# A change to a kernel

A Trainium2 kernel in Tile for eight cores. Each change is traced through the code before it is run; then its result is given, and at the end why.

## The inputs

From the reference program:

~~~python
kernel_name = 'mk_macaron_d1_jaxref_r4_257eb4'
_drawn_inputs = setup_float32
def setup_float32(seed: int=0):
    np.random.seed(seed)
    _w = jnp.asarray
    def _L0_attn_setup():
        import jax, jax.numpy as jnp
        import numpy as np
        MASK_VAL = -1000000000.0
        D_MODEL = 256
        N_HEADS = 16
        key = jax.random.key(0)
        ks = jax.random.split(key, 7)
        b, n, d = (2, 512, D_MODEL)
        def xavier(k, shape):
            fan_in, fan_out = (shape[1], shape[0])
            lim = float(np.sqrt(6.0 / (fan_in + fan_out)))
            return jax.random.uniform(k, shape, jnp.float32, -lim, lim)
        return {'x': jax.random.normal(ks[0], (b, n, d), jnp.float32), 'Wq': xavier(ks[1], (d, d)), 'bq': jnp.zeros((d,), jnp.float32), 'Wkv': xavier(ks[2], (2 * d, d)), 'bkv': jnp.zeros((2 * d,), jnp.float32), 'Wo': xavier(ks[3], (d, d)), 'bo': jnp.zeros((d,), jnp.float32)}
    _L0_attn_in = _L0_attn_setup()
    def _L0_ffn_setup():
        import jax, jax.numpy as jnp
        import numpy as np
        CAPACITY_FACTOR = 1.25
        key = jax.random.key(0)
        ks = jax.random.split(key, 6)
        B, S, H, E = (4, 1024, 256, 8)
        scale = 1.0 / np.sqrt(H)
        return {'tokens': jax.random.normal(ks[0], (B, S, H), dtype=jnp.float32), 'gate_w': jax.random.normal(ks[1], (E, H), dtype=jnp.float32) * scale, 'w1': jax.random.normal(ks[2], (E, H, H), dtype=jnp.float32) * scale, 'b1': jax.random.normal(ks[3], (E, H), dtype=jnp.float32) * 0.01, 'w2': jax.random.normal(ks[4], (E, H, H), dtype=jnp.float32) * scale, 'b2': jax.random.normal(ks[5], (E, H), dtype=jnp.float32) * 0.01}
    _L0_ffn_in = _L0_ffn_setup()
    _d = {'L0_attn_x': _L0_attn_in['x'], 'L0_attn_Wq': _L0_attn_in['Wq'], 'L0_attn_bq': _L0_attn_in['bq'], 'L0_attn_Wkv': _L0_attn_in['Wkv'], 'L0_attn_bkv': _L0_attn_in['bkv'], 'L0_attn_Wo': _L0_attn_in['Wo'], 'L0_attn_bo': _L0_attn_in['bo'], 'L0_ffn_gate_w': _L0_ffn_in['gate_w'], 'L0_ffn_w1': _L0_ffn_in['w1'], 'L0_ffn_b1': _L0_ffn_in['b1'], 'L0_ffn_w2': _L0_ffn_in['w2'], 'L0_ffn_b2': _L0_ffn_in['b2']}
    _x0 = _d['L0_attn_x']
    _d['L0_attn_x'] = jax.random.normal(jax.random.fold_in(jax.random.key(0), 1), (8, 1024, 256), dtype=_x0.dtype)
    del _x0
    return _d
def setup_float32(seed=0):
    import zlib
    import numpy as np
    out = dict(_drawn_inputs(seed))
    spreads = {'L0_attn_bq': (0.0, 0.8), 'L0_attn_bkv': (0.0, 0.1), 'L0_attn_bo': (0.0, 0.1)}
    factors = {}
    for name, (base, spread) in spreads.items():
        noise = np.random.default_rng([zlib.crc32(name.encode()), seed]).standard_normal(out[name].shape)
        drawn = base * np.exp(spread * noise) if base else spread * noise
        out[name] = jnp.asarray(drawn.astype(out[name].dtype))
    for name, factor in factors.items():
        out[name] = (out[name] * factor).astype(out[name].dtype)
    return out
def setup_inputs():
    return {k: jnp.asarray(v).astype(jnp.bfloat16) for k, v in setup_float32(0).items()}
~~~

## The kernel

This version passes the check below. Parts that the changes do not touch are left out, as marked.

~~~python
from concourse import mybir, bass
from concourse.masks import make_identity
BF = mybir.dt.bfloat16
F32 = mybir.dt.float32
I32 = mybir.dt.int32
AF = mybir.ActivationFunctionType
ALU = mybir.AluOpType
AX = mybir.AxisListType
RANKS = [list(range(8))]
EPS = 1e-5
CAP = 1280.0
def input_shard_spec():
# ... lines 13 to 15 left out
CHUNKS = [[0, 1], [2, 3], [4, 5], [6, 7]]
CH = {t: (c, i) for c, ts in enumerate(CHUNKS) for i, t in enumerate(ts)}
def load_all(k):
    nc, c = k.nc, k.const
    ins = k.ins
    k.xs = [c.tile([128, len(ts), 256], BF, name=f"xs{i}") for i, ts in enumerate(CHUNKS)]
    k.wq = c.tile([128, 2, 256], BF, name="wq")
    k.wk = c.tile([128, 2, 256], BF, name="wk")
    k.wv = c.tile([128, 2, 256], BF, name="wv")
    k.wo = c.tile([128, 2, 256], BF, name="wo")
    k.gate = c.tile([8, 256], BF, name="gate")
    k.brow = c.tile([1, 4, 256], BF, name="brow")
    warm = c.tile([1, 2], F32, name="warm")
    nc.vector.memset(warm[:], 0.0)
    k.wkv_in = ins["L0_attn_Wkv"][:, :].rearrange("(o p) i -> p o i", p=128)
    nc.scalar.dma_start(out=k.wq[:], in_=ins["L0_attn_Wq"][:, :].rearrange("(o p) i -> p o i", p=128))
    load_x(k, 0)
    nc.sync.dma_start(out=k.wk[:], in_=k.wkv_in[:, 0:2])
    nc.scalar.dma_start(out=k.brow[:, 0, :], in_=ins["L0_attn_bq"][None, :])
    nc.sync.dma_start(out=k.brow[:, 1:3, :], in_=ins["L0_attn_bkv"][None, :].rearrange("o (a d) -> o a d", a=2))
# ... lines 36 to 55 stand in the diff
    nc.vector.memset(k.zer[:], 0.0)
    k.ident = c.tile([128, 128], BF, name="ident")
    make_identity(nc, k.ident[:])
    k.hsel = c.tile([128, 8], BF, name="hsel")
    nc.gpsimd.memset(k.hsel[:], 1.0)
    nc.gpsimd.affine_select(out=k.hsel[:], in_=k.hsel[:], compare_op=ALU.is_ge, fill=0.0, base=0, pattern=[[-16, 8]], channel_multiplier=1)
    nc.gpsimd.affine_select(out=k.hsel[:], in_=k.hsel[:], compare_op=ALU.is_ge, fill=0.0, base=15, pattern=[[16, 8]], channel_multiplier=-1)
    k.mhalf = c.tile([128, 2], F32, name="mhalf")
    nc.vector.memset(k.mhalf[:], -0.5)
# ... lines 65 to 67 left out
    nc.vector.memset(k.fail[:], 0.0)
    k.cm1 = c.tile([128, 8], F32, name="cm1")
    k.cm2 = c.tile([128, 8], F32, name="cm2")
    nc.vector.memset(k.cm1[:], 0.0)
    nc.vector.memset(k.cm2[:], 0.0)
    k.rstd = {}
    k.l1s = c.tile([128, 8, 8], F32, name="l1s")
    for n, w in (("wqT", 256), ("wkT", 256), ("wvT", 256), ("woT", 264), ("wgl", 8)):
# ... lines 76 to 94 stand in the diff
def block_mask(k):
    nc, c = k.nc, k.const
    k.bm = c.tile([128, 8, 128], BF, name="bm")
    nc.vector.tensor_copy(k.bm[:], k.hsel[:].unsqueeze(2).to_broadcast([128, 8, 128]))
def named(k, shape, name):
# ... lines 100 to 107 stand in the diff
    return k.pS.tile(list(shape), dtype, name="S", tag="S")
def weights_T(k, src, dst, ps, eng="act"):
    nc = k.nc
    for db in range(2):
        for ob in range(2):
            nc.tensor.transpose(ps[:, db * 256 + ob * 128: db * 256 + ob * 128 + 128], src[:, ob, db * 128:db * 128 + 128], k.ident[:])
    (nc.scalar.copy if eng == "act" else nc.vector.tensor_copy)(dst[:].rearrange("p d o -> p (d o)"), ps[:, 0:512])
def weights_rest(k):
    nc, c = k.nc, k.const
    gf = c.tile([8, 256], F32, name="gf")
    gm = c.tile([8, 1], F32, name="gm")
    nc.vector.tensor_reduce(out=gm[:], in_=k.gate[:], op=ALU.add, axis=AX.X)
    nc.vector.tensor_scalar(out=gm[:], in0=gm[:], scalar1=1.0 / 256.0, scalar2=None, op0=ALU.mult)
    nc.vector.tensor_scalar(out=gf[:], in0=k.gate[:], scalar1=gm[:, 0:1], scalar2=None, op0=ALU.subtract)
# ... lines 122 to 128 stand in the diff
    k.gT = c.tile([128, 2, 2, 8], BF, name="gT")
# ... lines 130 to 136 stand in the diff
                                k.wo[:, ob, fb * 128:fb * 128 + 128], k.ident[:])
# ... lines 138 to 144 stand in the diff
            for i in range(2):
                nc.tensor.matmul(pw[:, fb * 8:fb * 8 + 8], k.wo[:, ob, fb * 128:fb * 128 + 128], k.gT[:, i, ob, :],
                                 start=(n == 0), stop=(n == 3))
                n += 1
    for i in range(2):
        for b in range(2):
            nc.tensor.matmul(pw[:, 16 + i * 2 + b:17 + i * 2 + b], k.brow[:, 2 + i, b * 128:b * 128 + 128], k.ones[0:1, 0:1],
                             start=True, stop=True)
    wgf = c.tile([128, 2, 8], F32, name="wgf")
    bcol = k.bcol = c.tile([128, 4], BF, name="bcol")
    nc.vector.tensor_copy(wgf[:].rearrange("p a e -> p (a e)"), pw[:, 0:16])
    nc.vector.tensor_copy(bcol[:], pw[:, 16:20])
    nc.vector.tensor_copy(k.woT[:, :, 256:264], wgf[:])
    nc.vector.tensor_sub(k.wgl[:], wgf[:], k.woT[:, :, 256:264])
# ... lines 159 to 165 stand in the diff
    nc.tensor.matmul(pc[0:1, 256:264], bcol[:, 2:3], k.gT[:, 1, 0, :], start=False, stop=False)
    nc.tensor.matmul(pc[0:1, 256:264], bcol[:, 3:4], k.gT[:, 1, 1, :], start=False, stop=False)
    for fb in range(2):
        nc.tensor.matmul(pc[0:1, 256:264], bcol[:, fb:fb + 1], k.wgl[:, fb, :], start=False, stop=False)
        nc.tensor.matmul(pc[0:1, 0:264], bcol[:, fb:fb + 1], k.woT[:, fb, :], start=False, stop=(fb == 1))
    cf = c.tile([1, 264], F32, name="cf")
    k.crow = c.tile([1, 2, 264], BF, name="crow")
    nc.vector.tensor_copy(cf[:], pc[0:1, 0:264])
    nc.vector.tensor_copy(k.crow[:, 0, :], cf[:])
# ... lines 175 to 181 stand in the diff
    nc.vector.tensor_copy(k.cb[:], pb[:, 0:264])
def ln_stats(k, c):
    nc, w = k.nc, k.work
    n = len(CHUNKS[c])
    xs = k.xs[c]
    mv = k.const.tile([128, n, 2], F32, name=f"mv{c}")
    ve = k.const.tile([128, n], F32, name=f"ve{c}")
    st = w.tile([128, n, 6], F32, name="st")
    for t in range(n):
        nc.vector.bn_stats(out=st[:, t, :], in_=xs[:, t, :])
    for t in range(n):
        nc.vector.bn_aggr(out=mv[:, t, :], in_=st[:, t, :])
    nc.vector.tensor_scalar(out=ve[:], in0=mv[:, :, 1], scalar1=EPS, scalar2=None, op0=ALU.add)
    rstd = k.const.tile([128, n], F32, name=f"rstd{c}")
# ... lines 196 to 198 left out
def ln_apply(k, c, eng=None):
    n = len(CHUNKS[c])
    xs, mv = k.xs[c], k.mv[c]
    xn = k.const.tile([128, n, 256], BF, name=f"xn{c}")
    for t in range(n):
        (eng or k.nc.vector).tensor_scalar(out=xn[:, t, :], in0=xs[:, t, :], scalar1=mv[:, t, 0:1], scalar2=k.rstd[c][:, t:t + 1],
                                           op0=ALU.subtract, op1=ALU.mult)
    k.xn[c] = xn
def xn_transpose_mm(k, c, px):
    n = len(CHUNKS[c])
    for t in range(n):
        for db in range(2):
            k.nc.tensor.transpose(px[:, db * 128 * n + t * 128:db * 128 * n + t * 128 + 128], k.xn[c][:, t, db * 128:db * 128 + 128], k.ident[:])
def xn_copy(k, c, px):
    n = len(CHUNKS[c])
    xT = k.const.tile([128, 2, 128 * n], BF, name=f"xT{c}")
    k.nc.vector.tensor_copy(xT[:], px[:, 0:256 * n].rearrange("p (d n) -> p d n", d=2))
    k.xT[c] = xT
def xn_transpose(k, c, px):
    xn_transpose_mm(k, c, px)
    xn_copy(k, c, px)
def qk_bias(k, c, which, ps):
    m = 128 * len(CHUNKS[c])
    for g in range(2):
        k.nc.tensor.matmul(ps[:, g * m:g * m + m], k.brow[:, which, 128 * g:128 * g + 128], k.ones[0:1, 0:m],
                           start=(g == 0), stop=False, skip_group_check=True)
def qk_mm(k, c, which, ps, bias=False):
    m = 128 * len(CHUNKS[c])
    wT = (k.wqT, k.wkT)[which]
    for g in range(2):
        for db in range(2):
            k.nc.tensor.matmul(ps[:, g * m:g * m + m], wT[:, db, 128 * g:128 * g + 128], k.xT[c][:, db, :], start=(not bias and db == 0),
                               stop=(db == 1), skip_group_check=True)
def bias_cols(k, ps):
    for i in range(4):
        k.nc.tensor.matmul(ps[:, i:i + 1], k.brow[:, i // 2, 128 * (i % 2):128 * (i % 2) + 128], k.ones[0:1, 0:1], start=True, stop=True)
    k.bqk = k.const.tile([128, 4], F32, name="bqk")
    k.nc.vector.tensor_copy(k.bqk[:], ps[:, 0:4])
def qk_evac(k, c, which, ps, act=False):
    m = 128 * len(CHUNKS[c])
    dst = named(k, [128, 2, m], f"{'qk'[which]}T{c}")
    (k.qT, k.kT)[which][c] = dst
    src = ps[:, 0:2 * m].rearrange("p (g n) -> p g n", g=2)
    if act:
        k.nc.scalar.copy(dst[:], src)
    else:
        k.nc.vector.tensor_tensor(out=dst[:], in0=src, in1=k.bqk[:, 2 * which:2 * which + 2].unsqueeze(2).to_broadcast([128, 2, m]), op=ALU.add)
def qk_part(k, c, which, ps):
    qk_mm(k, c, which, ps)
    qk_evac(k, c, which, ps)
def qb_piece(k, t, g, eng):
    c, i = CH[t]
    qb = named(k, [128, 2, 8, 128], f"qB{t}")
    eng.tensor_tensor(out=qb[:, g], in0=k.qT[c][:, g, 128 * i:128 * i + 128].unsqueeze(1).to_broadcast([128, 8, 128]),
                      in1=k.bm[:], op=ALU.mult)
    k.qB[t] = qb
def make_qb(k, t, mask, engs):
    c, i = CH[t]
    qb = named(k, [128, 2, 8, 128], f"qB{t}")
    for g in range(2):
# ... lines 259 to 292 stand in the diff
    for t in range(len(ts)):
        m = 0
        for db in range(2):
            for i in range(2):
# ... lines 297 to 309 stand in the diff
def make_sets():
    sets = []
    for t in range(8):
        kinds = [("full", kt) for kt in range(t)]
        kinds.insert(max(t - 1, 0) if t > 1 else t, ("diag", t))
        if t == 7:
            sets += [(t, kind, g, kt) for g in range(2) for kind, kt in kinds]
        else:
            sets += [(t, kind, g, kt) for kind, kt in kinds for g in range(2)]
    return sets
def scores_mm(k, t, kind, g, kt, S=None):
    nc = k.nc
    if S is None:
        S = psS(k)
    c, i = CH[kt]
    ks = k.kT[c][:, g, 128 * i:128 * i + 128]
    if kind == "full":
# ... lines 327 to 380 stand in the diff
        acc = k.acc.pop(t) if 1 in gs else k.acc[t]
    a, b = 8 * gs[0], 8 * gs[-1] + 8
    av = acc[:, 0:272].rearrange("p (h j) -> p h j", h=16)
    rs = w.tile([128, 16], F32, name="rs")
    nc.vector.reciprocal(rs[:, a:b], av[:, a:b, 16])
    on = named(k, [128, 256], f"on{t}")
    nc.vector.tensor_tensor(out=on[:, 16 * a:16 * b].rearrange("p (h j) -> p h j", j=16), in0=av[:, a:b, 0:16],
                            in1=rs[:, a:b].unsqueeze(2).to_broadcast([128, b - a, 16]), op=ALU.mult)
    k.on[t] = on
# ... lines 390 to 401 left out
def norm_scale(k, c, ps, one):
# ... lines 403 to 405 left out
    s = k.const.tile([128, 1], F32, name=f"scale{c}")
    nc.vector.tensor_scalar(out=s[:], in0=ps[:, 64:65], scalar1=0.0, scalar2=one, op0=ALU.is_le, op1=ALU.mult)
    return s
def scale_q(k, c, ps):
    s = norm_scale(k, c, ps, 1.0)
    k.nc.vector.tensor_scalar(out=k.qT[c][:], in0=k.qT[c][:], scalar1=s[:, 0:1], scalar2=None, op0=ALU.mult)
def squares(k, c):
    sq = k.work.tile([128, 2, 2, 256], BF, name="sq")
    for which, src in enumerate((k.qT[c], k.kT[c])):
        k.nc.vector.tensor_tensor(out=sq[:, which], in0=src[:], in1=src[:], op=ALU.mult)
    return sq
def flag_exchange(k):
    nc, w, cc = k.nc, k.work, k.cc
    cat = w.tile([128, 16], BF, name="cat")
    anyf = w.tile([128, 1], F32, name="anyf")
    nc.vector.tensor_reduce(out=anyf[:], in_=k.fail[:], op=ALU.max, axis=AX.X)
# ... lines 422 to 428 stand in the diff
    inc = cc.remote_dma_broadcast_einops(k.call[:], mine[:], remote_sem=cc.sems[8], repeat="R p f -> S p R f")
    cc.wait_inc(cc.sems[8], inc, acquire=[k.call[:]])
def flag_value(k):
    nc, w = k.nc, k.work
    k.tot = k.const.tile([1, 16], F32, name="tot")
    k.le = k.const.tile([1, 2, 8], I32, name="le")
    k.fi = k.const.tile([1, 4], I32, name="fi")
    nc.vector.tensor_reduce(out=k.tot[:], in_=k.call[0:1].rearrange("p r e -> p e r"), op=ALU.add, axis=AX.X)
# ... lines 437 to 440 left out
def slow_path(k):
    nc, tc, ins = k.nc, k.tc, k.ins
    with tc.sbuf_pool(name="sc", bufs=1) as sc, tc.sbuf_pool(name="sw", bufs=2) as sw:
        k.sc, k.sw = sc, sw
        k.identf = sc.tile([128, 128], F32, name="identf")
        nc.vector.tensor_copy(k.identf[:], k.ident[:])
        k.negm = sc.tile([128, 128], F32, name="negm")
        nc.gpsimd.memset(k.negm[:], 0.0)
        nc.gpsimd.affine_select(out=k.negm[:], in_=k.negm[:], compare_op=ALU.is_ge, fill=-4e9, base=0, pattern=[[-1, 128]],
# ... lines 450 to 452 left out
        for t in range(8):
            nc.vector.tensor_copy(x0[:, t, :], k.xo[t][:, 0:256])
        hard = nc.values_load(k.fi[0:1, 1:2], min_val=0, max_val=1)
        with tc.If(hard > 0):
            for t in range(8):
                c, i = CH[t]
                nc.vector.tensor_copy(x0[:, t, :], k.xs[c][:, i, :])
# ... lines 460 to 464 left out
        with tc.collective(replica_groups=RANKS, shared_outs=[b[:] for b in k.ball], sems=8) as cc:
            for t in range(8):
                ball = k.ball[t]
                inc = cc.remote_dma_broadcast_einops(ball[:], xf[:, 256 * t:256 * t + 256], remote_sem=cc.sems[t],
                                                     repeat="R p f -> S p R f")
                cc.wait_inc(cc.sems[t], inc, acquire=[ball[:]])
                nc.sync.dma_start(out=k.out[:, t * 128:t * 128 + 128, :].rearrange("r p d -> p r d"), in_=ball[:])
def slow_weights(k):
    nc, sc, sw, ins = k.nc, k.sc, k.sw, k.ins
    pg = psA(k, (128, 1024), BF)
    for db in range(2):
        nc.tensor.transpose(pg[:, 8 * db:8 * db + 8], k.gate[:, db * 128:db * 128 + 128], k.ident[0:8, 0:8])
    k.gTf = sc.tile([128, 2, 8], F32, name="gTf")
    nc.vector.tensor_copy(k.gTf[:].rearrange("p a e -> p (a e)"), pg[:, 0:16])
    b1 = sc.tile([8, 256], BF, name="b1")
    nc.sync.dma_start(out=b1[:], in_=ins["L0_ffn_b1"][:, :])
    pb = psA(k, (128, 1024), BF)
    for fb in range(2):
# ... lines 483 to 491 left out
        ps = psA(k, (128, 1024), BF)
# ... lines 493 to 497 left out
def slow_ln(k, x, name, f32):
# ... lines 499 to 501 left out
    for t in range(8):
        st = sw.tile([128, 6], F32, name="sst")
# ... lines 504 to 511 left out
        ps = psA(k)
        for db in range(2):
            nc.tensor.transpose(ps[:, db * 128:db * 128 + 128], xn[:, db * 128:db * 128 + 128], k.identf[:])
        src = ps[:, 0:256].rearrange("p (d n) -> p d n", d=2)
# ... lines 516 to 519 left out
def slow_moe(k, x, layer):
# ... lines 521 to 525 left out
    for t in range(8):
        ps = psA(k)
        for db in range(2):
            nc.tensor.matmul(ps[:, 0:8], xTf[:, db, t * 128:t * 128 + 128], k.gTf[:, db, :], start=(db == 0), stop=(db == 1))
        lg = sw.tile([128, 8], F32, name="slg")
        m8 = sw.tile([128, 8], F32, name="sm8")
# ... lines 532 to 546 left out
    ps = psA(k)
# ... lines 548 to 551 left out
    with tc.collective(replica_groups=RANKS, shared_outs=[every[:]], sems=1) as cc:
        inc = cc.remote_dma_broadcast_einops(every[:], mine[:], remote_sem=cc.sems[0], repeat="R p f -> S p R f")
        cc.wait_inc(cc.sems[0], inc, acquire=[every[:]])
    keep = sc.tile([128, 8], F32, name=f"keep{layer}")
    nc.vector.tensor_reduce(out=keep[:], in_=every[:].rearrange("p r e -> p e r"), op=ALU.add, axis=AX.X)
    nc.vector.tensor_scalar(out=keep[:], in0=keep[:], scalar1=CAP, scalar2=None, op0=ALU.is_le)
    nc.vector.tensor_tensor(out=pr[:], in0=pr[:], in1=keep[:].unsqueeze(1).to_broadcast([128, 8, 8]), op=ALU.mult)
    kept = sc.tile([1, 8], I32, name=f"kept{layer}")
    nc.vector.tensor_copy(kept[:], keep[0:1, :])
    for e in range(8):
        on = nc.values_load(kept[0:1, e:e + 1], min_val=0, max_val=1)
        with tc.If(on > 0):
            slow_expert(k, x, xTb, pr, e)
def slow_expert(k, x, xTb, pr, e):
# ... lines 566 to 568 left out
    nc.sync.dma_start(out=b2[:], in_=k.ins["L0_ffn_b2"][e:e + 1, :])
    for half in range(2):
        hT = sw.tile([128, 2, 512], BF, name="hT")
        for fb in range(2):
            ps = psA(k)
            for db in range(2):
                nc.tensor.matmul(ps[:], wT[:, 0, db, fb * 128:fb * 128 + 128], xTb[:, db, half * 512:half * 512 + 512],
                                 start=(db == 0), stop=(db == 1))
            hb = sw.tile([128, 512], F32, name="hb")
            u = sw.tile([128, 512], F32, name="hu")
            nc.vector.tensor_scalar(out=hb[:], in0=ps[:], scalar1=k.b1T[:, fb, e:e + 1], scalar2=None, op0=ALU.add)
            nc.vector.tensor_scalar(out=u[:], in0=hb[:], scalar1=-1.0, scalar2=80.0, op0=ALU.mult, op1=ALU.min)
            nc.scalar.activation(u[:], u[:], AF.Exp)
            nc.vector.tensor_scalar(out=u[:], in0=u[:], scalar1=1.0, scalar2=None, op0=ALU.add)
            nc.vector.reciprocal(u[:], u[:])
            nc.vector.tensor_tensor(out=hT[:, fb, :], in0=hb[:], in1=u[:], op=ALU.mult)
        for i in range(4):
            t = 4 * half + i
            ps = psA(k)
            nc.tensor.matmul(ps[:, 0:256], k.ones[0:1, 0:128], b2[:], start=True, stop=False)
            for fb in range(2):
                nc.tensor.matmul(ps[:, 0:256], hT[:, fb, i * 128:i * 128 + 128], wT[:, 1, fb, :], start=False, stop=(fb == 1))
            nc.vector.scalar_tensor_tensor(out=x[:, t, :], in0=ps[:, 0:256], scalar=pr[:, t, e:e + 1], in1=x[:, t, :],
                                           op0=ALU.mult, op1=ALU.add)
def slow_attention(k, x):
    nc, sc, sw = k.nc, k.sc, k.sw
    xTb, _ = slow_ln(k, x, "a", False)
    for c, ts in enumerate(CHUNKS):
        k.xT[c] = xTb[:, :, 128 * ts[0]:128 * ts[-1] + 128]
        qk_part(k, c, 0, psA(k))
        qk_part(k, c, 1, psA(k))
# ... lines 600 to 606 stand in the diff
        for h in range(16):
            g, j = h // 8, h % 8
            S = psS(k)[:].rearrange("p b n -> p (b n)")
            for c, ts in enumerate(CHUNKS):
                if ts[0] > t:
                    break
                a, b = 128 * ts[0], 128 * min(ts[-1], t) + 128
                nc.tensor.matmul(S[:, a:b], k.qB[t][:, g, j, :], k.kT[c][:, g, 0:b - a], start=True, stop=True)
            sb = sw.tile([128, 1024], F32, name="sb")
            if t:
                nc.vector.tensor_copy(sb[:, 0:n - 128], S[:, 0:n - 128])
            nc.vector.tensor_tensor(out=sb[:, n - 128:n], in0=S[:, n - 128:n], in1=k.negm[:], op=ALU.add)
            m = sw.tile([128, 2], F32, name="smax")
            nc.vector.tensor_reduce(out=m[:, 0:1], in_=sb[:, 0:n], op=ALU.max, axis=AX.X)
            nc.vector.tensor_scalar(out=m[:, 1:2], in0=m[:, 0:1], scalar1=-0.25, scalar2=None, op0=ALU.mult)
            P = sw.tile([128, 1024], BF, name="sP")
            nc.scalar.activation(P[:, 0:n], sb[:, 0:n], AF.Exp, bias=m[:, 1:2], scale=0.25)
            pt = psA(k, (128, 1024), BF)
            for kt in range(t + 1):
                nc.tensor.transpose(pt[:, kt * 128:kt * 128 + 128], P[:, kt * 128:kt * 128 + 128], k.ident[:])
            pT = sw.tile([128, 1024], BF, name="sPT")
            nc.vector.tensor_copy(pT[:, 0:n], pt[:, 0:n])
            for kt in range(t + 1):
                c, i = CH[kt]
                nc.tensor.matmul(acc[:, 17 * h:17 * h + 17], pT[:, kt * 128:kt * 128 + 128], k.v[c][:, i, h, :],
# ... lines 632 to 638 stand in the diff
        nc.vector.tensor_tensor(out=x[:, t, :], in0=pj[:, 0:256], in1=x[:, t, :], op=ALU.add)
        nc.vector.tensor_tensor(out=x[:, t, :], in0=k.cb[:, 0:256], in1=x[:, t, :], op=ALU.add)
def residual(k, t):
    c, i = CH[t]
# ... lines 643 to 673 stand in the diff
    nc.vector.max(out=m8[:], in_=lg[:])
# ... lines 675 to 690 stand in the diff
    ln_apply(k, 0)
    ln_stats(k, 1)
# ... lines 693 to 699 stand in the diff
    qk_mm(k, 0, 0, q0, bias=True)
    qk_mm(k, 0, 1, k0, bias=True)
    ln_apply(k, 1)
    x1 = SB()
    xn_transpose_mm(k, 1, x1)
    qk_evac(k, 0, 0, q0, act=True)
    sq0 = k.work.tile([128, 2, 2, 256], BF, name="sq")
    nc.scalar.activation(sq0[:, 1].rearrange("p g n -> p (g n)"), k0[:], AF.Square)
    nc.vector.tensor_tensor(out=sq0[:, 0], in0=k.qT[0][:], in1=k.qT[0][:], op=ALU.mult)
    qk_evac(k, 0, 1, k0, act=True)
    qb_piece(k, 0, 0, V)
    qb_piece(k, 1, 1, G)
    v_consts(k)
    nps = psS(k)
    bias_cols(k, nps[:, 1, :])
    nps = nps[:, 0, :]
    keep_warm(k, nps, 3)
    norm_mm(k, 0, sq0, nps)
    S = psS(k)
    keep_warm(k, S[:, 0, :], 1)
    scores_mm(k, *k.sets[0], S)
    xn_copy(k, 1, x1)
    s = norm_scale(k, 0, nps, 0.25)
# ... lines 723 to 740 stand in the diff
    scale_q(k, 1, nps)
    qb_piece(k, 2, 0, V)
    qb_piece(k, 2, 1, V)
# ... lines 744 to 830 stand in the diff
    k.nc, k.tc, k.ins, k.out = nc, tc, ins, outs[0]
    k.names, k.xo, k.mv, k.vz, k.pend = {}, {}, {}, {}, {}
# ... lines 833 to 844 stand in the diff
            flag = flag_value(k)
        with tc.If(flag > 0):
            slow_path(k)
~~~

## The check

Each version is built for the chip and then run in the instruction-level simulator with its race detector on. The run must end, and the outputs must be finite and agree with the reference within bounds. A version can fail by a data race, a semaphore race, a deadlock, NaN or inf, wrong values, a read of memory that it has not written, or a refusal by the build. The simulator fills memory that was never written with NaN and refuses most reads of bytes that still belong to an earlier tile. Tile gives a tile its slot at its first write; tiles of one tag take their slots in the order in which the code first writes them, while other ready work may be reordered; a deadlock over slots is found when the kernel is built.

## Change 1, to the kernel above

~~~diff
--- before.py
+++ after.py
@@ -36,20 +36,14 @@
     nc.scalar.activation(warm[:], warm[:], AF.Exp)
     load_x(k, 1)
     nc.sync.dma_start(out=k.wv[:], in_=k.wkv_in[:, 2:4])
+    load_x(k, 2)
+    load_x(k, 3)
+    nc.sync.dma_start(out=k.gate[:], in_=ins["L0_ffn_gate_w"][:, :])
+    nc.sync.dma_start(out=k.wo[:], in_=ins["L0_attn_Wo"][:, :].rearrange("(o p) i -> p o i", p=128))
+    nc.sync.dma_start(out=k.brow[:, 3, :], in_=ins["L0_attn_bo"][None, :])
 def load_x(k, c):
     a, b = 128 * CHUNKS[c][0], 128 * CHUNKS[c][-1] + 128
     k.nc.sync.dma_start(out=k.xs[c][:], in_=k.ins["L0_attn_x"][0, a:b, :].rearrange("(t p) d -> p t d", p=128))
-def load_late(k, what):
-    nc, ins = k.nc, k.ins
-    if what in (2, 3):
-        nc.vector.memset(k.xs[what][:, 0, 0:2], 0.0)
-        load_x(k, what)
-        return
-    nc.vector.memset(k.gate[:, 0:2], 0.0)
-    nc.vector.memset(k.wo[:, 0, 0:2], 0.0)
-    nc.sync.dma_start(out=k.gate[:], in_=ins["L0_ffn_gate_w"][:, :])
-    nc.sync.dma_start(out=k.wo[:], in_=ins["L0_attn_Wo"][:, :].rearrange("(o p) i -> p o i", p=128))
-    nc.sync.dma_start(out=k.brow[:, 3, :], in_=ins["L0_attn_bo"][None, :])
 def constants(k):
     nc, c = k.nc, k.const
     k.zer = c.tile([128, 512], BF, name="zer")
@@ -76,19 +70,20 @@
         setattr(k, n, c.tile([128, 2, w], BF, name=n))
 def masks(k):
     nc, c = k.nc, k.const
-    k.mask = c.tile([128, 192], BF, name="mask")
+    k.mask = c.tile([128, 64], BF, name="mask")
     nc.gpsimd.memset(k.mask[:], 1.0)
-    for (p0, c0) in ((0, 0), (64, 0), (64, 64), (0, 128)):
-        nc.gpsimd.affine_select(out=k.mask[p0:p0 + 64, c0:c0 + 64], in_=k.mask[p0:p0 + 64, c0:c0 + 64],
+    for p0 in (0, 64):
+        nc.gpsimd.affine_select(out=k.mask[p0:p0 + 64, :], in_=k.mask[p0:p0 + 64, :],
                                 compare_op=ALU.is_ge, fill=0.0, base=0, pattern=[[1, 64]], channel_multiplier=-1)
 def v_consts(k):
-    nc, c = k.nc, k.const
+    nc = k.nc
     for i, ts in enumerate(CHUNKS):
-        v = named(k, [128, len(ts), 24, 17], f"v{i}")
+        v = named(k, [128, len(ts), 16, 17], f"v{i}")
         nc.gpsimd.memset(v[:, :, :, 16], 1.0)
-        vz = named(k, [128, len(ts), 8, 2, 17], f"vz{i}")
-        nc.gpsimd.memset(vz[64:128, :, :, 0, :], 0.0)
-        nc.gpsimd.memset(vz[0:64, :, :, 1, :], 0.0)
+        for h in range(2):
+            vz = named(k, [128, len(ts), 8, 2, 17], f"vz{i}{h}")
+            nc.gpsimd.memset(vz[64:128, :, :, 0, :], 0.0)
+            nc.gpsimd.memset(vz[0:64, :, :, 1, :], 0.0)
 def norm_weights(k):
     k.hsel2 = k.const.tile([128, 8], BF, name="hsel2")
     k.nc.gpsimd.tensor_scalar(out=k.hsel2[:], in0=k.hsel[:], scalar1=10.25, scalar2=None, op0=ALU.mult)
@@ -100,8 +95,10 @@
     if name not in k.names:
         k.names[name] = k.const.tile(shape, BF, name=name)
     return k.names[name]
-def psA(k, shape=(128, 512), dtype=F32):
-    return k.pA.tile(list(shape), dtype, name="A", tag="A")
+def psA(k, shape=None, dtype=F32):
+    return psS(k, (128, 2, 512 if dtype == F32 else 1024), dtype)[:, 0, :]
+def psB(k, dtype=F32):
+    return k.pB.tile([128, 512 if dtype == F32 else 1024], dtype, name="B", tag="B")
 def psC(k):
     return k.pC.tile([128, 512], F32, name="C", tag="C")
 def psS(k, shape=(128, 2, 512), dtype=F32):
@@ -122,7 +119,7 @@
     ghl = c.tile([8, 2, 256], BF, name="ghl")
     nc.vector.tensor_copy(ghl[:, 0, :], gf[:])
     nc.vector.tensor_sub(ghl[:, 1, :], gf[:], ghl[:, 0, :])
-    pg = psA(k, (128, 1024), BF)
+    pg = psB(k, BF)
     for i in range(2):
         for db in range(2):
             nc.tensor.transpose(pg[:, (i * 2 + db) * 8:(i * 2 + db) * 8 + 8], ghl[:, i, db * 128:db * 128 + 128], k.ident[0:8, 0:8])
@@ -130,7 +127,7 @@
     nc.vector.tensor_copy(k.gT[:].rearrange("p a b e -> p (a b e)"), pg[:, 0:32])
 def weights_out(k):
     nc, c = k.nc, k.const
-    ps = psA(k, (128, 1024), BF)
+    ps = psB(k, BF)
     for fb in range(2):
         for ob in range(2):
             nc.tensor.transpose(ps[:, fb * 256 + ob * 128: fb * 256 + ob * 128 + 128],
@@ -138,7 +135,7 @@
     nc.vector.tensor_copy(k.woT[:, :, 0:256], ps[:, 0:512].rearrange("p (f o) -> p f o", f=2))
 def weights_out2(k):
     nc, c = k.nc, k.const
-    pw = psA(k)
+    pw = psB(k)
     for fb in range(2):
         n = 0
         for ob in range(2):
@@ -159,7 +156,7 @@
 def weights_out3(k):
     nc, c = k.nc, k.const
     bcol = k.bcol
-    pc = psA(k)
+    pc = psB(k)
     nc.tensor.matmul(pc[0:1, 0:256], k.ones[0:1, 0:1], k.brow[:, 3, :], start=True, stop=False)
     nc.tensor.matmul(pc[0:1, 256:264], bcol[:, 2:3], k.gT[:, 0, 0, :], start=False, stop=False)
     nc.tensor.matmul(pc[0:1, 256:264], bcol[:, 3:4], k.gT[:, 0, 1, :], start=False, stop=False)
@@ -175,7 +172,7 @@
     nc.vector.tensor_sub(k.crow[:, 1, :], cf[:], k.crow[:, 0, :])
 def weights_out4(k):
     nc, c = k.nc, k.const
-    pb = psA(k)
+    pb = psB(k)
     nc.tensor.matmul(pb[:, 0:264], k.ones[0:1, 0:128], k.crow[:, 0, :], start=True, stop=False)
     nc.tensor.matmul(pb[:, 0:264], k.ones[0:1, 0:128], k.crow[:, 1, :], start=False, stop=True)
     k.cb = c.tile([128, 264], F32, name="cb")
@@ -259,34 +256,26 @@
         engs[g].tensor_tensor(out=qb[:, g], in0=k.qT[c][:, g, 128 * i:128 * i + 128].unsqueeze(1).to_broadcast([128, 8, 128]),
                               in1=mask[:], op=ALU.mult)
     k.qB[t] = qb
-def v_tile(k, c, t, eng):
+def v_tile(k, c, t):
     nc = k.nc
     n = len(CHUNKS[c])
     xT = k.xT[c]
-    v = named(k, [128, n, 24, 17], f"v{c}")
+    v = named(k, [128, n, 16, 17], f"v{c}")
     k.v[c] = v
-    wodd = k.wvT[:].rearrange("p d (q s j) -> p d q s j", s=2, j=16)
-    ps = psA(k)
+    ps = psB(k)[:, 0:256]
     for db in range(2):
-        nc.tensor.matmul(ps[:, 0:256], xT[:, db, t * 128:t * 128 + 128], k.wvT[:, db, :], start=(db == 0), stop=(db == 1))
-    for half in range(2):
-        src = t * 128 + 64 * (1 - half)
-        for db in range(2):
-            nc.tensor.matmul(ps[64 * half:64 * half + 64, 256:384], xT[:, db, src:src + 64], wodd[:, db, :, 1, :],
-                             start=(db == 0), stop=(db == 1))
-    src = ps[:, 0:384].rearrange("p (h j) -> p h j", j=16)
-    if eng is nc.scalar:
-        eng.copy(v[:, t, :, 0:16], src)
-    else:
-        eng.tensor_copy(v[:, t, :, 0:16], src)
-    vz = named(k, [128, n, 8, 2, 17], f"vz{c}")
-    k.vz[c] = vz
-    nc.gpsimd.tensor_copy(vz[0:64, t, :, 0, :], v[0:64, t, 0:16:2, :])
-    nc.gpsimd.tensor_copy(vz[64:128, t, :, 1, :], v[64:128, t, 16:24, :])
+        nc.tensor.matmul(ps, xT[:, db, t * 128:t * 128 + 128], k.wvT[:, db, :], start=(db == 0), stop=(db == 1))
+    nc.vector.tensor_copy(v[:, t, :, 0:16], ps.rearrange("p (h j) -> p h j", j=16))
+    z0, z1 = [named(k, [128, n, 8, 2, 17], f"vz{c}{h}") for h in range(2)]
+    k.vz[c] = (z0, z1)
+    nc.gpsimd.tensor_copy(z0[0:64, t, :, 0, :], v[0:64, t, 0:16:2, :])
+    nc.gpsimd.tensor_copy(z1[64:128, t, :, 1, :], v[64:128, t, 1:16:2, :])
+    nc.sync.dma_start(out=z0[64:128, t, :, 1, :], in_=v[0:64, t, 1:16:2, :])
+    nc.sync.dma_start(out=z1[0:64, t, :, 0, :], in_=v[64:128, t, 0:16:2, :])
 def gate1(k, c):
     nc, w = k.nc, k.work
     xT = k.xT[c]
-    ps = psA(k)
+    ps = psB(k)
     ts = CHUNKS[c]
     std = w.tile([128, 2], F32, name="std")
     nc.vector.tensor_mul(std[:, 0:len(ts)], k.ve[c][:], k.rstd[c][:])
@@ -297,13 +286,13 @@
                 nc.tensor.matmul(ps[:, 8 * t:8 * t + 8], xT[:, db, t * 128:t * 128 + 128], k.gT[:, i, db, :],
                                  start=(m == 0), stop=(m == 3))
                 m += 1
-    lg = w.tile([128, 2, 8], F32, name="lg")
-    nc.vector.tensor_copy(lg[:, 0:len(ts)].rearrange("p t e -> p (t e)"), ps[:, 0:8 * len(ts)])
+    m8 = w.tile([128, 2, 8], F32, name="m8")
     for t in range(len(ts)):
-        m8 = w.tile([128, 8], F32, name="m8")
-        nc.vector.max(out=m8[:], in_=lg[:, t, :])
-        nc.vector.scalar_tensor_tensor(out=k.cm1[:], in0=lg[:, t, :], scalar=m8[:, 1:2], in1=k.cm1[:], op0=ALU.is_ge, op1=ALU.add)
-        nc.vector.tensor_scalar(out=k.l1s[:, ts[t], :], in0=lg[:, t, :], scalar1=std[:, t:t + 1], scalar2=None, op0=ALU.mult)
+        nc.vector.max(out=m8[:, t, :], in_=ps[:, 8 * t:8 * t + 8])
+    for t in range(len(ts)):
+        nc.vector.tensor_scalar(out=k.l1s[:, ts[t], :], in0=ps[:, 8 * t:8 * t + 8], scalar1=std[:, t:t + 1], scalar2=None, op0=ALU.mult)
+        nc.vector.scalar_tensor_tensor(out=k.cm1[:], in0=ps[:, 8 * t:8 * t + 8], scalar=m8[:, t, 1:2], in1=k.cm1[:],
+                                       op0=ALU.is_ge, op1=ALU.add)
 def keep_warm(k, ps, n):
     for _ in range(n):
         k.nc.tensor.matmul(ps, k.zer[:, 0:128], k.zer[:, 0:ps.shape[1]], start=True, stop=True)
@@ -327,54 +316,56 @@
         for b in range(2):
             nc.tensor.matmul(S[:, b, :], ks, k.qB[t][:, g, 4 * b:4 * b + 4].rearrange("p h n -> p (h n)"), start=True, stop=True)
         return S
-    for step in range(4):
-        for b in range(2):
-            qv = k.qB[t][:, g, 4 * b:4 * b + 4].rearrange("p (a s) n -> p a s n", s=2)
-            Sv = S[:, b, 0:384].rearrange("p (a n) -> p a n", a=2)
-            if step == 0:
-                nc.tensor.matmul(Sv[0:64, :, 0:128], ks[:, 0:64], qv[:, :, 0, :], start=True, stop=True)
-            elif step == 1:
-                nc.tensor.matmul(Sv[64:128, :, 64:128], ks[:, 64:128], qv[:, :, 0, 64:128], start=True, stop=True)
-            elif step == 2:
-                nc.tensor.matmul(Sv[0:64, :, 128:192], ks[:, 64:128], qv[:, :, 1, 64:128], start=True, stop=True)
-            else:
-                o = Sv[64:128].rearrange("p a (b n) -> p a b n", b=3)[:, :, 0:3:2, :]
-                nc.tensor.matmul(o, ks[:, 0:64], qv[:, :, 1, :].rearrange("p a (b n) -> p a b n", b=2), start=True, stop=True)
+    qv = k.qB[t][:, g].rearrange("p (b a s) n -> p b a s n", a=2, s=2)
+    Sv = S[:].rearrange("p b (a n) -> p b a n", a=2)
+    for b in range(2):
+        for h in range(2):
+            for s in range(2):
+                a0, a1 = (0, 128) if h == 0 else (128, 192)
+                nc.tensor.matmul(Sv[64 * s:64 * s + 64, b, :, a0:a1], ks[:, 64 * h:64 * h + 64], qv[:, b, :, s, 64 * h:128],
+                                 start=True, stop=True)
     return S
 def scores_exp(k, t, kind, g, kt, S):
     nc = k.nc
     P = k.pp.tile([128, 2, 512], BF, name="P", tag="P")
-    w = 512 if kind == "full" else 384
-    nc.scalar.activation(P[:, :, 0:w], S[:, :, 0:w], AF.Exp, scale=k.scale.get(t, 0.25))
+    if kind == "full":
+        o, i = P[:], S[:]
+    else:
+        o, i = [x[:].rearrange("p b (a n) -> p (b a) n", a=2)[:, :, 0:192] for x in (P, S)]
+    nc.scalar.activation(o, i, AF.Exp, scale=k.scale.get(t, 0.25))
     return P
 def diag_mask(k, P):
-    pv = P[:, :, 0:384].rearrange("p b (c n) -> p b c n", c=2)
-    k.nc.vector.tensor_tensor(out=pv, in0=pv, in1=k.mask[:].unsqueeze(1).unsqueeze(1).to_broadcast([128, 2, 2, 192]), op=ALU.mult)
+    pv = P[:].rearrange("p b (a c n) -> p (b a) c n", a=2, c=4)[:, :, 0:3:2, :]
+    k.nc.vector.tensor_tensor(out=pv, in0=pv, in1=k.mask[:].unsqueeze(1).unsqueeze(1).to_broadcast([128, 4, 2, 64]), op=ALU.mult)
 def get_acc(k, t):
     if t not in k.acc:
         a = psC(k)
         k.acc[t] = a
-        k.nc.tensor.matmul(a[:, 0:272], k.zer[:, 0:128], k.zer[:, 0:272], start=True, stop=False, skip_group_check=True)
+        if t == 0:
+            k.nc.tensor.matmul(a[:, 0:272], k.zer[:, 0:128], k.zer[:, 0:272], start=True, stop=False, skip_group_check=True)
     return k.acc[t]
 def emit_pv(k, t, kind, g, kt, P):
     nc = k.nc
+    fresh = t not in k.acc and t > 0
     acc = get_acc(k, t)
     c, i = CH[kt]
     v = k.v[c][:, i]
-    def mm(out, lhsT, rhs):
-        nc.tensor.matmul(out, lhsT, rhs, start=False, stop=False, skip_group_check=True)
+    def mm(out, lhsT, rhs, start=False):
+        nc.tensor.matmul(out, lhsT, rhs, start=start, stop=False, skip_group_check=True)
     if kind == "full":
         for j in range(8):
             h = 8 * g + j
-            mm(acc[:, 17 * h:17 * h + 17], P[:, j // 4, 128 * (j % 4):128 * (j % 4) + 128], v[:, h, :])
+            mm(acc[:, 17 * h:17 * h + 17], P[:, j // 4, 128 * (j % 4):128 * (j % 4) + 128], v[:, h, :], start=(fresh and j == 0))
     else:
+        z0, z1 = [z[:, i] for z in k.vz[c]]
         for j in range(4):
             q = 4 * g + j
-            o = 192 * (j % 2)
+            o = 256 * (j % 2)
             b = j // 2
-            mm(acc[0:64, 34 * q:34 * q + 34], P[:, b, o:o + 64], k.vz[c][:, i, q].rearrange("p s j -> p (s j)"))
-            mm(acc[64:128, 34 * q:34 * q + 17], P[:, b, o + 64:o + 128], v[:, 2 * q, :])
-            mm(acc[64:128, 34 * q + 17:34 * q + 34], P[:, b, o + 128:o + 192], v[:, 16 + q, :])
+            r0, r1 = [z[:, q].rearrange("p s j -> p (s j)") for z in (z0, z1)]
+            mm(acc[0:64, 34 * q:34 * q + 34], P[:, b, o:o + 64], r0)
+            mm(acc[64:128, 34 * q:34 * q + 34], P[:, b, o + 64:o + 128], r0)
+            mm(acc[64:128, 34 * q:34 * q + 34], P[:, b, o + 128:o + 192], r1)
 def finish_norm(k, t, acc=None, gs=(0, 1)):
     nc, w = k.nc, k.work
     if acc is None:
@@ -422,7 +413,7 @@
     nc.vector.scalar_tensor_tensor(out=cat[:, 0:8], in0=anyf[:].to_broadcast([128, 8]), scalar=-32768.0, in1=k.cm1[:],
                                    op0=ALU.mult, op1=ALU.add)
     nc.vector.tensor_copy(cat[:, 8:16], k.cm2[:])
-    ps = psA(k)
+    ps = psB(k)
     nc.tensor.matmul(ps[:, 0:16], k.ones[:, 0:128], cat[:], start=True, stop=True)
     mine = w.tile([128, 16], F32, name="mine")
     nc.vector.tensor_copy(mine[:], ps[:, 0:16])
@@ -600,7 +591,7 @@
         for i, t in enumerate(ts):
             qb_piece(k, t, 0, nc.vector)
             qb_piece(k, t, 1, nc.vector)
-            v_tile(k, c, i, nc.vector)
+            v_tile(k, c, i)
     for t in range(8):
         acc = psC(k)
         n = 128 * t + 128
@@ -632,7 +623,7 @@
                                  start=(kt == 0), stop=(kt == t))
         finish_norm(k, t, acc)
         finish_T(k, t)
-        oT = k.oT.pop(t)
+        oT = k.oT[t]
         pj = psA(k)
         for fb in range(2):
             nc.tensor.matmul(pj[:, 0:256], oT[:, fb, :], k.woT[:, fb, 0:256], start=(fb == 0), stop=(fb == 1))
@@ -643,31 +634,27 @@
     k.xcb[t] = k.work.tile([128, 256], F32, name="xcb")
     k.nc.gpsimd.tensor_tensor(out=k.xcb[t][:], in0=k.xs[c][:, i, :], in1=k.cb[:, 0:256], op=ALU.add)
     k.nc.gpsimd.tensor_tensor(out=k.l1s[:, t, :], in0=k.l1s[:, t, :], in1=k.cb[:, 256:264], op=ALU.add)
-def finish_T(k, t):
+def finish_T(k, t, fbs=(0, 1)):
     nc, w = k.nc, k.work
-    of = k.on.pop(t)
-    pt = psA(k, (128, 1024), BF)
-    for fb in range(2):
-        nc.tensor.transpose(pt[:, fb * 128:fb * 128 + 128], of[:, fb * 128:fb * 128 + 128], k.ident[:])
-    oT = w.tile([128, 2, 128], BF, name="oT")
-    nc.vector.tensor_copy(oT[:].rearrange("p a n -> p (a n)"), pt[:, 0:256])
+    of = k.on[t]
+    pt = psB(k, BF)
+    n = len(fbs)
+    for i, fb in enumerate(fbs):
+        nc.tensor.transpose(pt[:, i * 128:i * 128 + 128], of[:, fb * 128:fb * 128 + 128], k.ident[:])
+    oT = named(k, [128, 2, 128], f"oT{t}")
+    nc.vector.tensor_copy(oT[:, fbs[0]:fbs[-1] + 1].rearrange("p a n -> p (a n)"), pt[:, 0:128 * n])
     k.oT[t] = oT
 def finish_out(k, t):
     nc, w = k.nc, k.work
-    oT = k.oT.pop(t)
-    pj = psA(k)
+    oT = k.oT[t]
+    pj = psB(k)
     nc.tensor.matmul(pj[:, 0:264], oT[:, 0, :], k.woT[:, 0, :], start=True, stop=False)
     for fb in range(2):
         nc.tensor.matmul(pj[:, 256:264], oT[:, fb, :], k.wgl[:, fb, :], start=False, stop=False, skip_group_check=True)
     nc.tensor.matmul(pj[:, 0:264], oT[:, 1, :], k.woT[:, 1, :], start=False, stop=True)
     xo = k.const.tile([128, 256], BF, name=f"xo{t}")
     nc.vector.tensor_tensor(out=xo[:], in0=pj[:, 0:256], in1=k.xcb[t][:], op=ALU.add)
-    ball = k.ball[t]
-    k.xo[t] = xo
-    cc = k.cc
-    inc = cc.remote_dma_broadcast_einops(ball[:], xo[:], remote_sem=cc.sems[t], repeat="R p f -> S p R f")
-    cc.wait_inc(cc.sems[t], inc, acquire=[ball[:]])
-    nc.sync.dma_start(out=k.out[:, t * 128:t * 128 + 128, :].rearrange("r p d -> p r d"), in_=ball[:])
+    send_out(k, t, xo)
     lg = w.tile([128, 8], F32, name="lg2")
     nc.vector.tensor_tensor(out=lg[:], in0=pj[:, 256:264], in1=k.l1s[:, t, :], op=ALU.add)
     m8 = w.tile([128, 8], F32, name="m8")
@@ -675,16 +662,23 @@
     nc.vector.scalar_tensor_tensor(out=k.cm2[:], in0=lg[:], scalar=m8[:, 1:2], in1=k.cm2[:], op0=ALU.is_ge, op1=ALU.add)
     if t == 7:
         flag_exchange(k)
+def send_out(k, t, xo):
+    nc = k.nc
+    ball = k.ball[t]
+    k.xo[t] = xo
+    cc = k.cc
+    inc = cc.remote_dma_broadcast_einops(ball[:], xo[:], remote_sem=cc.sems[t], repeat="R p f -> S p R f")
+    cc.wait_inc(cc.sems[t], inc, acquire=[ball[:]])
+    nc.sync.dma_start(out=k.out[:, t * 128:t * 128 + 128, :].rearrange("r p d -> p r d"), in_=ball[:])
 def prologue(k, emit):
     nc = k.nc
     V, G, ACT = nc.vector, nc.gpsimd, nc.scalar
     SB = lambda: psS(k, (128, 2, 1024), BF)[:, 0, :]
-    A = lambda: psA(k, (128, 1024), BF)
     constants(k)
     warm = psC(k)
     keep_warm(k, warm[:], 5)
     ln_stats(k, 0)
-    weights_T(k, k.wq, k.wqT, A())
+    weights_T(k, k.wq, k.wqT, psS(k, (128, 2, 1024), BF)[:, 0, :])
     weights_T(k, k.wk, k.wkT, SB())
     norm_weights(k)
     block_mask(k)
@@ -693,7 +687,7 @@
     masks(k)
     keep_warm(k, warm[:], 3)
     xn_transpose(k, 0, SB())
-    q0, k0 = psA(k), psC(k)
+    q0, k0 = psS(k)[:, 0, :], psC(k)
     keep_warm(k, k0[:], 2)
     qk_bias(k, 0, 0, q0)
     qk_bias(k, 0, 1, k0)
@@ -723,18 +717,15 @@
     k.scale[0] = k.scale[1] = s[:, 0:1]
     k.pend[0] = scores_exp(k, *k.sets[0], S)
     qb_piece(k, 0, 1, V)
-    q1, k1 = psA(k), psC(k)
-    qk_mm(k, 1, 0, q1)
+    qk_part(k, 1, 0, psB(k))
     emit(1)
     qb_piece(k, 1, 0, V)
     emit(2)
-    qk_evac(k, 1, 0, q1)
-    qk_mm(k, 1, 1, k1)
-    qk_evac(k, 1, 1, k1)
+    qk_part(k, 1, 1, psB(k))
     emit(3)
     sq1 = squares(k, 1)
-    nps = psA(k)
-    keep_warm(k, nps[:], 1)
+    nps = psB(k)
+    keep_warm(k, nps[:], 2)
     norm_mm(k, 1, sq1, nps)
     emit(4)
     weights_T(k, k.wv, k.wvT, psC(k)[:].bitcast(BF))
@@ -744,87 +735,79 @@
     qb_piece(k, 3, 0, G)
     qb_piece(k, 3, 1, G)
     emit(5)
-    load_late(k, 2)
-    load_late(k, 3)
-    load_late(k, "rest")
 def attention(k):
     nc = k.nc
     V, G, ACT = nc.vector, nc.gpsimd, nc.scalar
     k.sets = sets = make_sets()
     jobs = {}
-    A = lambda: psA(k, (128, 1024), BF)
     def emit(i):
         k.pend[i] = scores_exp(k, *sets[i], scores_mm(k, *sets[i]))
     def at(i, f, *a, **kw):
         jobs.setdefault(i, []).append(lambda: f(*a, **kw))
-    first = 8
-    pv = {}
-    for i, (t, kind, g, kt) in enumerate(sets):
-        j = i + (3 if kind == "full" else 4)
-        j = max(j, first + i // 2)
-        pv.setdefault(j, []).append(i)
-        if kind == "diag":
-            at(max(i + 3, 6), lambda i=i: diag_mask(k, k.pend[i]))
+    diags = [i for i, s in enumerate(sets) if s[1] == "diag"]
+    for n, i in enumerate(diags):
+        at(max(i + 3, (6, 7, 9, 10)[n] if n < 4 else 0), lambda i=i: diag_mask(k, k.pend[i]))
     def project(c, i):
         st = {}
-        at(i, ln_apply, k, c)
-        at(i + 1, lambda: xn_transpose(k, c, A()))
-        at(i + 2, lambda: qk_part(k, c, 0, psA(k)))
-        at(i + 3, lambda: qk_part(k, c, 1, psA(k)))
+        at(i - 1, ln_apply, k, c)
+        at(i, lambda: xn_transpose(k, c, psB(k, BF)))
+        at(i + 1, lambda: qk_part(k, c, 0, psB(k)))
+        at(i + 2, lambda: qk_part(k, c, 1, psB(k)))
         def n1():
             st["sq"] = squares(k, c)
-            st["ps"] = psA(k)
+            st["ps"] = psB(k)
             norm_mm(k, c, st["sq"], st["ps"])
-        at(i + 4, n1)
-        at(i + 5, lambda: scale_q(k, c, st["ps"]))
+        at(i + 3, n1)
+        at(i + 4, lambda: scale_q(k, c, st["ps"]))
         a, b = CHUNKS[c]
-        at(i + 6, qb_piece, k, a, 0, V)
-        at(i + 7, qb_piece, k, a, 1, V)
-        at(i + 6, qb_piece, k, b, 0, G)
-        at(i + 6, qb_piece, k, b, 1, G)
-    at(6, v_tile, k, 0, 0, V)
-    at(6, v_tile, k, 0, 1, V)
-    at(7, v_tile, k, 1, 0, V)
-    at(8, v_tile, k, 1, 1, V)
-    at(8, ln_stats, k, 2)
-    project(2, 9)
-    at(16, weights_rest, k)
-    at(17, weights_out, k)
-    at(18, weights_out2, k)
-    at(19, weights_out3, k)
-    at(20, weights_out4, k)
-    at(21, v_tile, k, 2, 0, V)
-    at(22, v_tile, k, 2, 1, V)
-    at(24, gate1, k, 0)
-    at(27, gate1, k, 1)
-    at(30, gate1, k, 2)
-    at(31, ln_stats, k, 3)
-    project(3, 32)
-    at(38, v_tile, k, 3, 0, V)
-    at(39, v_tile, k, 3, 1, V)
-    at(40, gate1, k, 3)
-    outs = {0: 25, 1: 28, 2: 41, 3: 43, 4: 45, 5: 47}
-    for t in range(8):
-        last = max(i for i, s in enumerate(sets) if s[0] == t)
-        end = [j for j in pv if last in pv[j]][0]
-        o = outs.get(t, end + 1)
+        at(i + 5, qb_piece, k, a, 0, V)
+        at(i + 6, qb_piece, k, a, 1, V)
+        at(i + 5, qb_piece, k, b, 0, G)
+        at(i + 5, qb_piece, k, b, 1, G)
+    for n in range(4):
+        at(6 + n, v_tile, k, n // 2, n % 2)
+    at(7, ln_stats, k, 2)
+    project(2, 10)
+    for n, f in enumerate((weights_rest, weights_out, weights_out2, weights_out3, weights_out4)):
+        at(15 + n, f, k)
+    at(20, v_tile, k, 2, 0)
+    at(21, v_tile, k, 2, 1)
+    at(22, gate1, k, 0)
+    at(23, gate1, k, 1)
+    at(23, ln_stats, k, 3)
+    at(24, gate1, k, 2)
+    project(3, 26)
+    at(32, v_tile, k, 3, 0)
+    at(33, v_tile, k, 3, 1)
+    at(34, gate1, k, 3)
+    for t in range(7):
+        o = 35 + 3 * t if t < 6 else 60
         at(o, residual, k, t)
         at(o, finish_T, k, t)
         at(o + 1, finish_out, k, t)
+    at(62, residual, k, 7)
     prologue(k, emit)
+    todo = list(range(len(sets)))
+    last = {t: max(n for n, s in enumerate(sets) if s[0] == t) for t in range(8)}
     for i in range(6, 80):
+        for f in jobs.get(i, ()):
+            f()
         if i < len(sets):
             emit(i)
-        for j in pv.get(i, ()):
-            t, kind, g, kt = sets[j]
-            emit_pv(k, t, kind, g, kt, k.pend.pop(j))
-            last = max(n for n, s in enumerate(sets) if s[0] == t)
-            if j == last:
-                finish_norm(k, t, None, (1,) if t == 7 else (0, 1))
-            elif t == 7 and j == last - 8:
-                finish_norm(k, t, None, (0,))
-        for f in jobs.get(i, ()):
-            f()
+        for _ in range(2):
+            if todo and i >= max(10, todo[0] + (3 if sets[todo[0]][1] == "full" else 4)):
+                j = todo.pop(0)
+                t, kind, g, kt = sets[j]
+                emit_pv(k, t, kind, g, kt, k.pend.pop(j))
+                if t == 7 and j == last[7] - 8:
+                    finish_norm(k, t, None, (0,))
+                    finish_T(k, t, (0,))
+                elif t == 7 and j == last[7]:
+                    finish_norm(k, t, None, (1,))
+                    finish_T(k, t, (1,))
+                    finish_out(k, t)
+                elif j == last[t]:
+                    finish_norm(k, t)
 def kernel(tc, ins, outs):
     nc = tc.nc
     k = K()
@@ -833,12 +816,12 @@
     k.qB, k.kT, k.acc, k.xT, k.xn, k.ve, k.v, k.on, k.oT, k.qT, k.scale, k.xcb = [{} for _ in range(12)]
     ET = mybir.EngineType
     with tc.sbuf_pool(name="const", bufs=1) as k.const, tc.sbuf_pool(name="work", bufs=3) as k.work, \
-            tc.psum_pool(name="pS", bufs=3) as k.pS, tc.psum_pool(name="pA", bufs=1) as k.pA, \
+            tc.psum_pool(name="pS", bufs=3) as k.pS, tc.psum_pool(name="pB", bufs=1) as k.pB, \
             tc.psum_pool(name="pC", bufs=1) as k.pC:
         load_all(k)
         k.ball = [k.const.tile([128, 8, 256], BF, name=f"ball{t}") for t in range(8)]
         k.call = k.const.tile([128, 8, 16], F32, name="call")
-        with tc.sbuf_pool(name="pp", bufs=12) as k.pp, \
+        with tc.sbuf_pool(name="pp", bufs=16) as k.pp, \
                 tc.collective(replica_groups=RANKS, shared_outs=[b[:] for b in k.ball] + [k.call[:]], sems=9) as k.cc:
             with tc.manual_schedule(engines={ET.PE, ET.Activation, ET.DVE, ET.Pool}):
                 attention(k)
~~~

### Trace

1. The hunks, in order:
- `load_all` now issues `load_x` 2 and 3, gate, wo and bo. `load_late` and its memsets go.
- `mask` shrinks to [128,64]. `v` goes from 24 to 16 heads. `vz{c}` becomes `vz{c}0` and `vz{c}1`.
- `psA` becomes bank 0 of an "S" tile. The new `psB` has one slot. The weight helpers move to `psB`.
- `v_tile` drops the swapped-half matmuls and adds two `nc.sync` DMAs. `gate1` reads PSUM directly.
- Diagonal scores, exp, mask and PV get a 256-column stride. The zero matmul in `get_acc` stays only for t=0.
- `finish_T` takes `fbs` and stores a named `oT{t}`. `send_out` is split off.
- The prologue moves its PSUM tiles. `attention` gets new job times, with jobs before `emit`. `pp` has 16 buffers.

2. Early loads. `xs`, `gate`, `wo` and `brow` are const tiles, and each region is written by one DMA before its readers in program order. The removed memsets only delayed the DMAs. `brow[:, 3, :]` is still written before `weights_out2` and `weights_out3` read it. Closed.

3. PSUM space. "S" has 3 slots of 2 banks, B one bank and C one bank, which is 8 of 8. A BF `psB` of 1024 elements is 2048 bytes, one bank. A BF "S" tile is 2×1024×2 bytes, two banks.

4. SBUF growth per partition. `pp` adds 4×2048 = 8192 bytes. `vz` holds 8 tiles of 1088 bytes, adding 4352, while `v` loses 2176. `oT` adds 4096 and releases about 1536 from work. The main path's tiles (qB 32768, ball 32768, pp 32768, others about 77 KiB) leave room under 208 KiB. The slow path opens its pools outside the `pp` block.

5. Does the prologue's "S" rotation cycle? First writes: S1 wq, S2 wk, S3 xn0, S4 q0, S5 x1, S6 nps, S7 scores 0, S8 emit 1, S9 emit 2. S4 needs S1's ACT copy, S5 needs S2's copy, and S6 needs `xn_copy` of chunk 0. S7 needs both ACT reads of q0, S8 needs `xn_copy(k, 1, x1)`, and S9 needs `norm_scale` and the `bqk` copy. Each release stands earlier in program order.

6. Does single-slot `psB` deadlock when a tile lives across steps? The candidate is `st["ps"]`, written in `n1` at i+3 and read by `scale_q` at i+4. For `project(2, 10)` these are steps 13 and 14. The `v_tile` jobs are at 6 to 9, 20, 21, 32 and 33, and the weight jobs at 15 to 19. For `project(3, 26)` they are 29 and 30. `gate1` runs at 22, 23, 24 and 34, and finishing starts at 35. No `psB` falls between. In the prologue, only `emit(4)` and a `psC` transpose stand between `nps` and `scale_q(k, 1, nps)`. Closed.

7. PV schedule by hand. Sets 0-1 are t=0, 2-5 t=1, 6-11 t=2, 12-19 t=3, 20-29 t=4, 30-41 t=5, 42-55 t=6, 56-71 t=7. Step 10 takes sets 0 and 1, step 11 takes 2 and 3, step 15 takes 10 and 11. Step 17 takes only 14, because 15 needs 18. Step 20 takes 16, and step 21 takes 17 and 18. From there a full set j goes at j+3.
- Set 55 goes at 58, before `finish_T(6)` at 60. Set 41 goes at 44, before `finish_T(5)` at 50.
- Set 71 goes at 74, inside `range(6, 80)`. `residual(7)` at 62 precedes it.
- At most 11 P tiles are live, at step 10, against 16 slots.

8. Producers for those steps. qB of tiles 4 and 5 is emitted at 15 and 16 and first used at 20. Tiles 6 and 7 come at 31 and 32, used at 42. v of chunk 2 comes at 20 and 21, first used by t=4's PV at 23 or later. v of chunk 3 comes at 32 and 33. Masks for sets 0, 1, 4, 5 run at 6, 7, 9, 10, with PV at 10 and 12. Later masks run at i+3, in jobs, ahead of PV at i+4 or later.

9. Diagonal layout. In `Sv`, a has stride 256. Partitions 64s hold head 4b+2a+s. Columns 0:128 are keys 0-63 against all queries, and 128:192 are keys 64-127 against queries 64-127. `qv[:, b, :, s, 64 * h:128]` gives [128,2,128] then [128,2,64], matching the outputs. Exp covers 0:192 of each 256. The mask takes c=0 and c=2, columns 0:64 and 128:192, both key-versus-query triangles. Columns 192:256 are neither written nor read on the diagonal.

10. Do the z tiles match? For P columns o:o+64, the lower partitions hold even-head keys 0-63 and the upper ones odd-head keys 0-63. z0 has v[0:64] even in `[0:64, s=0]` and, by DMA, v[0:64] odd in `[64:128, s=1]`. The other halves are zero from `v_consts`. z1 does the same with v[64:128]. Column 16 comes along in the 17-wide copies. Tile tracks the DMA reads of `v` and the PE reads of z. The DMAs step partitions only in dim 0, so addressing holds.

11. Dropping the zeroing matmul: can PV add to stale data? For t>0 the first set is full, g=0, and `start=(fresh and j == 0)` applies to 17 columns. The Trainium skill's PSUM page says such a matmul clears the bits over the whole bank on the written quadrants, here all four, and a later matmul overwrites where the bit is clear. Each g's columns get a full set before its diagonal: for t=1 sets 2 and 3 precede 4 and 5, and for t=7 six full sets per g precede. t=0, all diagonal, keeps its zeros. For t=7 the half read takes columns 0:136, already complete. `qk_bias` needs the same rule.

12. Slot C: acc t+1 is first written after `finish_norm(t)` in program order, even with two sets in one step. `pop` happens only when `1 in gs`, so t=7 keeps its tile between halves.

13. `gate1` gives each VectorE instruction one PSUM tensor, with scalars and `cm1` in SBUF, which is legal. The tag `m8` now carries two shapes and is sized to the larger. l1s and cm1 keep their formulas.

14. `finish_T(7, (0,))` writes `oT[:, 0:1]`, `(1,)` writes `oT[:, 1:2]`, and then `finish_out` reads both. `named` returns the same tile. In the slow path, `psA` returns [128,512] or [128,1024], fitting every printed use, and `v_tile` has its new signature.

15. SP is not in `manual_schedule`, but the v DMAs at 6 to 33 get their `v` copies from DVE before DVE writes the `xo` tiles for the output DMAs from 36 on, so likely none of these z DMAs waits on a remote arrival.

16. No fault was found. The riskiest access is accumulation into a fresh acc without zeroing, closed by `start=(fresh and j == 0)` together with the set order. Next is the z exchange, closed by the two DMAs and the `v_consts` zeros. The remaining doubt is builder behaviour on lines left out. The forecast is a pass.

Verdict before the run: it passes the check (chance of passing: 84 in 100).

### Result

The version passed the check.

## Why change 1 passed

A near version deadlocked:

~~~text
concourse.bass_interp.DeadlockException: Deadlock detected!
Tile B_405 (needed by I-406, InstMatmult from kernel.py::110) is waiting for a slot of tag 'B' (without tag= or offset=, a tile's tag is its name) of pool 'pB' (bufs=1); all of that tag's slots are held by B_381.
If the tiles on a line above must be live at the same time, raise bufs= for their tag or give some of them another tag.
Core 0, ins I-407, InstMatmult from kernel.py::110 deadlocked waiting for instruction I-406, InstMatmult from kernel.py::110 to start in instruction I-407
[cut]
~~~

From that version to this one:

~~~diff
--- before.py
+++ after.py
@@ -729,5 +729,5 @@
     norm_mm(k, 1, sq1, nps)
     emit(4)
-    weights_T(k, k.wv, k.wvT, psB(k, BF))
+    weights_T(k, k.wv, k.wvT, psC(k)[:].bitcast(BF))
     scale_q(k, 1, nps)
     qb_piece(k, 2, 0, V)
~~~

The place closest to breaking is the one-slot pool `pB` in the prologue. `nps = psB(k)` is filled by `norm_mm(k, 1, sq1, nps)`. Its last reader is `scale_q(k, 1, nps)`, whose `norm_scale` reads `ps[:, 64:65]`. Any tile of tag "B" first written between those calls must wait for a slot that frees only after the later `scale_q`.

The near version put one there: `weights_T(k, k.wv, k.wvT, psB(k, BF))`. Its first transpose needs the slot, and under `manual_schedule` PE must issue `norm_scale`'s matmul, on which the reader that frees it depends, after that transpose, so neither proceeds. The message fits: a matmul needs B_405 while B_381 holds the only slot (`bufs=1`). It names line 110, which by the hunk headers is the `nc.tensor.transpose` in `weights_T`. The wv call is the only `weights_T` call on a B tile, so B_405 is the wv transpose tile. The B tile first written just before it in the code is `nps`, so B_381 is `nps`.

Here the transpose uses `psC(k)[:].bitcast(BF)`. The previous C tile, `k0`, had its last reader, `qk_evac(k, 0, 1, k0, act=True)`, earlier, and the first accumulator comes at step 10.

The jobs keep the same spacing: `n1` and `scale_q` fall at 13 and 14, then 29 and 30, and no other B tile is first written between them. The check's text states that a tile gets its slot at its first write, and the message states that B_381 still held the only one. Neither states how long a slot is held; Tile releases a tile only after all of its accesses, here up to the read in `norm_scale`.

On a chip. No chip run of this version is shown, and a pass in the simulator leaves that open.

The trace in hindsight. The forecast was right. Step 6 decided it: it took the single B slot, placed `n1` and `scale_q` at 13/14 and 29/30, and noted that in the prologue only `emit(4)` and "a psC transpose" stand between. That is the line the near version changed.

One step is false in a detail. Step 5 says "S7 needs both ACT reads of q0", but q0 has one ACT read, `qk_evac(k, 0, 0, q0, act=True)`; the Square and the second evacuation read k0. The order it concludes still holds.

The pass settles, in the simulator, the doubt about builder behaviour and the dropped zeroing matmul.

To carry over. When PSUM users move into a pool with one slot under `manual_schedule`, list for each tile its first write and its last access, read or write, and check that no other tile of that tag is first written between them in program order, helper calls included.
